# A change to a kernel

A Trainium2 kernel in raw Bass. Each change is traced through the code before it is run; then its result is given, and at the end why.

## The inputs

The reference program's inputs, by name, type and shape:

~~~text
x: float32 [64, 32, 512]
cond_128: float32 [64, 128]
fside_S_0: float32 [32]
L0_cond_W0: float32 [128, 128]
L0_cond_b0: float32 [128]
L0_cond_W1: float32 [128, 128]
L0_cond_b1: float32 [128]
L0_cond_W2: float32 [128, 8]
L0_cond_b2: float32 [8]
L0_cond_weight: float32 [8, 32, 32, 1]
L0_cond_bias_k: float32 [8, 32]
L0_attn_in_proj_w: float32 [10304, 512]
L0_attn_conv_weight: float32 [6144, 4]
L0_attn_conv_bias: float32 [6144]
L0_attn_dt_bias: float32 [64]
L0_attn_A_log: float32 [64]
L0_attn_D: float32 [64]
L0_attn_norm_weight: float32 [4096]
L0_attn_out_proj_w: float32 [512, 4096]
L0_cond2_weight: float32 [32, 8, 9]
L0_cond2_c_weight: float32 [32, 128]
L0_ffn_weight: float32 [512, 512]
L0_ffn_bias: float32 [512]
L0_ffn_centroids: float32 [64, 512]
L0_ffn_assignments: int32 [512]
~~~

## The kernel

This version passes the check below. Parts that the changes do not touch are left out, as marked.

~~~python
from contextlib import ExitStack
import concourse.bass as bass
from concourse import mybir
from concourse.alu_op_type import AluOpType as ALU
F32 = mybir.dt.float32
FR = mybir.dt.float32r
I32 = mybir.dt.int32
ACT = mybir.ActivationFunctionType
AX = mybir.AxisListType
NT = 16
NS = 32
XP = 520
# ... lines 13 to 18 left out
class Queue:
    def __init__(self, book, step=1):
        self.items, self.book = [], book
    def wait(self, kind, key):
        self.items.append(("wait", kind, key))
    def op(self, fn, kind=None, key=None, step=1):
        if kind is not None:
            events = self.book.setdefault(kind, {})
            assert key not in events, (kind, key)
            events[key] = (len(events) + 1) * step
        self.items.append(("op", fn, kind, step))
# ... lines 30 to 41 left out
def adaln_attn_ffn_kernel(nc, x, emb, gin, b2, wbank, biask, w_in, w_dt, w_out, prm, cst, cw4, ctxw,
                          w_ffn, b_ffn, asg, x2s, out):
    ctx = ExitStack()
    with ctx:
        def sb(name, shape, dt=F32):
            return ctx.enter_context(nc.sbuf_tensor(name, shape, dt))
        acc = sb("acc", [128, NT, XP])
        xh = sb("xh", [128, 4, 1024], FR)
        xl = sb("xl", [128, 4, 1024], FR)
# ... lines 51 to 87 left out
        rs = sb("rs", [128, 4])
        mh = sb("mh", [128, 2])
        C = sb("C", [128, C_END])
        P = sb("P", [128, P_END])
        AW = sb("AW", [128, NT, 32])
# ... lines 93 to 99 left out
        cxb = sb("cxb", [128, NT])
# ... lines 101 to 103 left out
        PS = ctx.enter_context(nc.psum_tensor("PS", [128, 8, 512], F32))
        PP, PT, PG, PY, PO = (0, 1, 4), 2, 3, (5, 6), (7, 7, 5, 6)
        SEG = (7, 6)
        TB = (PT, PO[2], PT, PO[0])
# ... lines 108 to 123 left out
        for T in range(4):
            sp.op(lambda e, T=T: e.dma_start(acc[:, T, 4:516], x[T]), f"ld_x0{T}", 0, 16)
# ... lines 126 to 131 left out
        for c in range(1, 4):
            sp.op(lambda e, c=c: e.dma_start(acc[:, 4 * c:4 * c + 4, 4:516], x[4 * c:4 * c + 4].rearrange("t p d -> p t d")),
# ... lines 134 to 148 left out
        def split_w_hi(u, m):
            q = 10 * u + m
            act.wait(f"ld_w{q % RW}", (u, m))
            if u >= 1:
                act.wait("proj", (2 * u - 1, m))
            act.op(lambda e: e.copy(wh[:, m, :], rw[:, q % RW, :]), "w_hi", (u, m))
        def split_w_lo(u, m):
            q = 10 * u + m
            pool.wait("w_hi", (u, m))
            pool.op(lambda e: e.tensor_tensor(wl[:, m, :], rw[:, q % RW, :], f(wh[:, m, :]), ALU.subtract), "w_lo", (u, m))
        def split_o_hi(u, j):
            q, c = 4 * u + j, P_NW + 4 * (u % 8) + j
            act.wait(f"ld_o{q % RO}", (u, j))
            if u >= 1:
                act.wait("O", (2 * u - 1, 3))
            act.op(lambda e: e.mul(oh[:, j, :], ro[:, q % RO, :], P[:, c:c + 1]), "o_hi", (u, j))
        def split_o_lo(u, j):
            q, c = 4 * u + j, P_NW + 4 * (u % 8) + j
            dve.wait("o_hi", (u, j))
            dve.op(lambda e: e.scalar_tensor_tensor(out=ol[:, j, :], in0=ro[:, q % RO, :], scalar=P[:, c:c + 1],
                                                    in1=f(oh[:, j, :]), op0=ALU.mult, op1=ALU.subtract), "o_lo", (u, j))
# ... lines 170 to 173 left out
        def keep_busy(times):
            pe.wait("ones", 0)
            for _ in range(times):
                pe.op(lambda e: e.matmul(PS[:, PP[0], :], yh[:, 0, 0:128], yh[:, 0, :], start=True, stop=True))
        act.wait("mh", 0)
        act.op(lambda e: e.activation(s4[:, 7:8], mh[:, 0:1], ACT.Gelu), "table", 0)
        dve.op(lambda e: e.memset(acc[:, :, 0:4], 0.0), "pad", 0)
        dve.op(lambda e: e.memset(acc[:, :, 516:520], 0.0), "pad", 1)
# ... lines 182 to 262 left out
        def side_inputs():
            dve.wait("ld_c4", 0)
            dve.op(lambda e: e.tensor_tensor(w4[:, :, :].rearrange("p q o -> p (q o)"), y[:, 1, 0:96], C[:, C_WM:C_WM + 96],
                                             ALU.mult), "w4", 0)
            cxt = yq[:, 128:192].rearrange("p (t b) -> p t b", b=4)
            dve.wait("cx", 0)
            dve.op(lambda e: e.tensor_tensor(cxt, PS[:, PG, 128:192].rearrange("p (t b) -> p t b", b=4),
                                             bc(C[:, C_B4:C_B4 + 4].rearrange("p (o b) -> p o b", o=1), 128, 16, 4), ALU.mult),
                   "cxm", 0)
            dve.wait("cxm", 0)
            dve.op(lambda e: e.tensor_reduce(yq[:, 192:208], cxt, AX.X, ALU.add), "cxm", 1)
            dve.wait("cxm", 1)
            dve.op(lambda e: e.tensor_scalar(cxb[:, :], yq[:, 192:208], P[:, P_FS:P_FS + 1], None, ALU.add), "cxm", 2)
# ... lines 276 to 287 left out
        def X_bank(T):
            return (PT, PO[0], PY[1], PP[2], PY[0], PO[0], PY[1], PY[0])[T] if T < 8 else PT
# ... lines 290 to 302 left out
        def X_pe(T, free):
# ... lines 304 to 315 left out
            for k in range(4):
                fn = lambda e, k=k: e.matmul(PS[:, bank, 128 * k:128 * k + 128], acc[:, T, 4 + 128 * k:132 + 128 * k],
                                             bd, start=False, stop=(k == 3))
                pe.op(fn, "X", T) if k == 3 else pe.op(fn)
        def X_split(T, dst_h=None):
# ... lines 321 to 325 left out
            dve.op(lambda e: e.tensor_tensor(xl[:, :, a:a + 128], src, f(xh[:, :, a:a + 128]), ALU.subtract), "xl", T)
        def D_bank(b):
            return PT
        def D_pe(b, free):
            a = 512 * (b % 2)
            pe.wait("wd", 0)
            pe.wait("wdl", 0)
            pe.wait("xl", 4 * b + 3)
            for w in free:
                pe.wait(*w)
            n = 0
            for k in range(4):
                for w, v in ((wdh, xh), (wdh, xl), (wdl, xh)):
                    fn = lambda e, k=k, w=w, v=v, n=n: e.matmul(PS[0:64, D_bank(b), :], w[:, 64 * k:64 * k + 64],
                                                                v[:, k, a:a + 512], start=(n == 0), stop=(n == 11))
                    pe.op(fn, "D", b) if n == 11 else pe.op(fn)
                    n += 1
        def D_chain(b):
# ... lines 344 to 346 left out
            def step(fn):
                if count[0]:
                    dve.wait("dch", (b, count[0] - 1))
                dve.op(fn, "dch", (b, count[0]))
# ... lines 351 to 362 left out
                                                       ACT.Relu, bias=bias), "dre", (b, r))
                act.wait("dv", (b, 1))
                act.op(lambda e: e.activation(x, da[:, :], ACT.Exp, scale=-1.0), "de", b)
            def add_two():
                dve.wait("de", b)
                step(lambda e: e.tensor_scalar(da[:, :], x, 2.0, None, ALU.add))
            def plus_max():
                dve.wait("dre", (b, 1))
                step(lambda e: e.scalar_tensor_tensor(out=dr[:, :], in0=dr[:, :], scalar=2.0, in1=d, op0=ALU.mult, op1=ALU.add))
            def last():
                dve.wait("al", 1)
                dve.wait("dch", (b, count[0] - 1))
                dve.op(lambda e: e.tensor_scalar(da[:, :], dr[:, :], scol[:, :], -120.0, ALU.mult, ALU.max), "dsp", b)
            fns = [lambda e: e.reciprocal(dr[:, :], da[:, :]),
                   lambda e: e.tensor_tensor(da[:, :], x, dr[:, :], ALU.mult),
                   lambda e: e.tensor_tensor(x, da[:, :], da[:, :], ALU.mult),
                   lambda e: e.tensor_scalar(dr[:, :], x, ATANH[4], None, ALU.mult)]
            fns += [lambda e, c=c: e.scalar_tensor_tensor(out=dr[:, :], in0=dr[:, :], scalar=c, in1=x, op0=ALU.add, op1=ALU.mult)
                    for c in ATANH[3:0:-1]]
            fns.append(lambda e: e.scalar_tensor_tensor(out=x, in0=dr[:, :], scalar=ATANH[0], in1=x, op0=ALU.add, op1=ALU.mult))
            fns.append(lambda e: e.scalar_tensor_tensor(out=dr[:, :], in0=x, scalar=1.0, in1=da[:, :], op0=ALU.add, op1=ALU.mult))
            return [first, add_two] + [lambda fn=fn: step(fn) for fn in fns] + [plus_max, last]
        def DT_pe(b, free):
            pe.wait("dsp", b)
            for w in free:
                pe.wait(*w)
            for i, src in enumerate((dr[:, 0:128], dr[:, 128:256], da[:, 0:128], da[:, 128:256])):
                fn = lambda e, i=i, src=src: e.transpose(PS[:, SEG[0], 128 * i:128 * i + 128], src, ident)
                pe.op(fn, "DT", b) if i == 3 else pe.op(fn)
        def DT_split(b):
            a = 4 * (b % 2)
            turned = lambda t: t[:, a:a + 4, :].rearrange("p (r i) c -> p i r c", r=2)
            dt, av_ = (PS[:, SEG[0], k:k + 256].rearrange("p (i r c) -> p i r c", i=2, r=2) for k in (0, 256))
            act.wait("DT", b)
            act.op(lambda e: e.copy(turned(dtt), dt), "dtt", b)
            act.op(lambda e: e.copy(turned(ah), av_), "ah", b)
            dve.wait("ah", b)
# ... lines 400 to 406 stand in the diff
            return n // 16, (n % 16) // 2, n % 2
        def proj(n, m):
            half, g, tb = who(n)
            u, q, a = n // 2, 10 * n + m, 512 * (n % 2)
            pe.wait("w_hi", (u, m))
            pe.wait("w_lo", (u, m))
            pe.wait("xl", 4 * (2 * half + tb) + 3)
            if q >= 3:
                pn, pm_ = divmod(q - 3, 10)
                if pm_ < 6:
                    pe.wait("tap", (pn, pm_, 2))
                else:
                    pe.wait("ev", (pn, pm_))
            elif q == 2:
                pe.wait("xl", 3)
            bank = PP[q % 3]
            i = 0
            for k in range(4):
                for w, v in ((wh, xh), (wh, xl), (wl, xh)):
                    fn = lambda e, k=k, w=w, v=v, i=i: e.matmul(PS[:, bank, :], w[:, m, 128 * k:128 * k + 128],
                                                                v[:, k, a:a + 512], start=(i == 0), stop=(i == 11))
                    pe.op(fn, "proj", (n, m)) if i == 11 else pe.op(fn)
                    i += 1
        def evac(n, m):
            half, g, tb = who(n)
            q = 10 * n + m
            bank = PP[q % 3]
            act.wait("proj", (n, m))
            if m < 6:
                z = 6 * n + m
                if z >= 2:
                    act.wait("silu", divmod(z - 2, 6))
                c = 6 * g + m
                if z == 0:
                    act.wait("mx", 1)
                    act.wait("wd", 0)
# ... lines 443 to 445 left out
                act.op(lambda e: e.activation(cb[:, z % 2, :], PS[:, bank, :], ACT.Identity, bias=P[:, P_CB + c:P_CB + c + 1],
                                              scale=P[:, P_CW + 4 * c + 3:P_CW + 4 * c + 4]), "ev", (n, m))
            else:
                act.wait(*(("yg", (n - 1, 3)) if n >= 1 else ("mxp", (3, 1))))
                act.op(lambda e: e.activation(gate[:, m - 6, :], PS[:, bank, :], ACT.Silu), "ev", (n, m))
        def taps(n, m):
            half, g, tb = who(n)
            z, c = 6 * n + m, 6 * g + m
            cv = cb[:, z % 2, :].rearrange("p (s t) -> p s t", t=32)
            pv = PS[:, PP[(10 * n + m) % 3], :].rearrange("p (s t) -> p s t", t=32)
            dve.wait("ev", (n, m))
            for i, d in enumerate((1, 2, 3)):
                w = P[:, P_CW + 4 * c + 3 - d:P_CW + 4 * c + 4 - d]
                dve.op(lambda e, d=d, w=w: e.scalar_tensor_tensor(out=cv[:, :, d:32], in0=pv[:, :, 0:32 - d], scalar=w,
                                                                  in1=cv[:, :, d:32], op0=ALU.mult, op1=ALU.add),
                       "tap", (n, m, i))
                if i < 2:
                    dve.wait("tap", (n, m, i))
        def silu(n, m):
            z = 6 * n + m
            act.wait("tap", (n, m, 2))
            if m < 2:
                if n >= 1:
                    act.wait("G", n - 1)
                dst = (Bs, Cs)[m]
            else:
                if n >= 1:
                    act.wait("T", (n - 1, 3))
                    act.wait("xsd", (n - 1, 3))
                else:
                    act.wait("mxp", (1, 1))
                dst = xs[:, m - 2, :]
            act.op(lambda e: e.activation(dst, cb[:, z % 2, :], ACT.Silu), "silu", (n, m))
        def xsd_op(n, j):
            half, g, tb = who(n)
            act.wait("silu", (n, 2 + j))
            act.wait(*(("y", (n - 1, 3)) if n >= 1 else ("mxp", (3, 1))))
            c = P_D + 4 * g + j
            act.op(lambda e: e.mul(xsd[:, j, :], xs[:, j, :], P[:, c:c + 1]), "xsd", (n, j))
        def av(n):
            half, g, tb = who(n)
            b = 2 * half + tb
            pool.wait("dtt", b)
            pool.wait("ah", b)
            pool.wait("alo", b)
            if n >= 1:
                pool.wait("O", (n - 1, 3))
            for src, dst, kind in ((ah, avh, "avh"), (al, avl, "avl")):
                pool.op(lambda e, src=src, dst=dst: e.tensor_tensor(
                    dst.rearrange("p (i h t) -> p i h t", i=4, h=8),
                    bc(f(src[:, 4 * tb:4 * tb + 4, 8 * g:8 * g + 8]).rearrange("p i (h o) -> p i h o", o=1), 128, 4, 8, 32),
                    bc(C[:, C_V:C_V + 32].rearrange("p (a b t) -> p a b t", a=1, b=1), 128, 4, 8, 32), ALU.mult), kind, n)
        def seg(n):
            pe.wait("avh", n)
            pe.wait("avl", n)
            pe.wait("uf", 1)
            if n == 0:
                pe.wait("alo", 0)
            for r in range(2):
                if r == 0 and n - 1 in block_at:
                    pe.wait("ah", block_at[n - 1])
                    pe.wait("alo", block_at[n - 1])
                if n >= 1:
                    pe.wait("acc", (n - 1, 1 + 2 * r))
                else:
                    pe.wait("xl", 5 + r)
                pe.op(lambda e, r=r: e.matmul(PS[:, SEG[r], :], uf[:, :], avh[:, 512 * r:512 * r + 512], start=True, stop=False))
                pe.op(lambda e, r=r: e.matmul(PS[:, SEG[r], :], uf[:, :], avl[:, 512 * r:512 * r + 512], start=False, stop=True),
                      "seg", (n, r))
        def expo(n):
            for r in range(2):
                act.wait("seg", (n, r))
                if n >= 1:
                    act.wait("M", (n - 1, 3))
                act.op(lambda e, r=r: e.activation(Lt[:, 512 * r:512 * r + 512], PS[:, SEG[r], :], ACT.Exp), "L", (n, r))
        def A(n, i):
            a = 128 * i
            if i == 0 and n in block_at:
                pe.wait("dre", (block_at[n], 1))
            if i == 0:
                for m in range(6):
                    pe.wait("silu", (n, m))
                if n >= 1:
                    pe.wait("dtx", (n - 1, 2))
                else:
                    pe.wait("alo", 0)
            elif i == 1:
                pe.wait(*(("acc", (n - 1, 2)) if n >= 1 else ("xl", 7)))
            elif i == 2:
                pe.wait("dtx", (n, 0))
            else:
                pe.wait("L", (n, 0))
            for j in range(4):
                fn = lambda e, j=j: e.transpose(PS[:, TB[i], 128 * j:128 * j + 128], xs[:, j, a:a + 128], ident)
                pe.op(fn, "T", (n, i)) if j == 3 else pe.op(fn)
        def G_all(n):
            pe.wait("silu", (n, 0))
            pe.wait("silu", (n, 1))
            pe.wait(*shared[0])
            shared[0] = ("Gm", n)
            for i in range(4):
                for q in range(4):
                    a = 128 * i + 32 * q
                    fn = lambda e, i=i, q=q, a=a: e.matmul(PS[32 * q:32 * q + 32, PG, 32 * i:32 * i + 32], Bs[:, a:a + 32],
                                                           Cs[:, a:a + 32], start=True, stop=True)
                    pe.op(fn, "G", n) if i == 3 and q == 3 else pe.op(fn)
        def G_mask(n):
            dve.wait("G", n)
            if n >= 1:
                dve.wait("M", (n - 1, 3))
            dve.op(lambda e: e.tensor_tensor(
                gmt[:, :, :].rearrange("p i (q t) -> p i q t", q=2),
                bc(PS[:, PG, 0:128].rearrange("p (i o t) -> p i o t", i=4, o=1), 128, 4, 2, 32),
                bc(C[:, C_GM:C_GM + 64].rearrange("p (o q t) -> p o q t", o=1, q=2), 128, 4, 2, 32), ALU.mult), "Gm", n)
        def A_dve(n, i):
            half, g, tb = who(n)
            z, r = 4 * n + i, i % 2
            dve.wait("T", (n, i))
            dve.wait("dtt", 2 * half + tb)
            if z >= 2:
                dve.wait("Y", divmod(z - 2, 4))
            dve.op(lambda e: e.tensor_tensor(
                dtx[:, r, :].rearrange("p (h c) -> p h c", h=8), PS[:, TB[i], :].rearrange("p (h c) -> p h c", h=8),
                bc(dtt[:, 4 * tb + i, 8 * g:8 * g + 8].rearrange("p (h o) -> p h o", o=1), 128, 8, 64), ALU.mult), "dtx", (n, i))
        def M_dve(n, i):
            r = i % 2
            if i >= 2 or n >= 1:
                dve.wait("Y", divmod(4 * n + i - 2, 4))
            dve.wait("L", (n, i // 2))
            dve.wait("Gm", n)
            dve.op(lambda e: e.tensor_tensor(
                Mb[:, r], bc(Lt[:, 256 * i:256 * i + 256].rearrange("p (h o t) -> p h o t", h=8, o=1), 128, 8, 2, 32),
                bc(gmt[:, i, :].rearrange("p (o q t) -> p o q t", o=1, q=2), 128, 8, 2, 32), ALU.mult), "M", (n, i))
        def Y(n, i):
# ... lines 580 to 584 left out
            if i == 0:
                pe.wait("L", (n, 1))
                pe.wait("dtx", (n, 1))
                if n >= 1:
                    pe.wait("acc", (n - 1, 3))
                else:
                    pe.wait("xl", 7)
            for h in range(8):
                for q in range(2):
                    c, p = 64 * (h % 2), slice(64 * q, 64 * q + 64)
                    fn = lambda e, h=h, q=q, c=c, p=p: e.matmul(
                        PS[c:c + 64, PY[q], 256 * r + 64 * (h // 2):256 * r + 64 * (h // 2) + 64],
                        dtx[p, r, 64 * h:64 * h + 64], Mb[p, r, h], start=True, stop=True)
                    pe.op(fn, "Y", (n, i)) if h == 7 and q else pe.op(fn)
        def y_dve(n, i):
            z, r, a = 4 * n + i, i % 2, 128 * i
            dve.wait("Y", (n, i | 1))
# ... lines 602 to 614 left out
            for m in range(6, 10):
                dve.wait("ev", (n, m))
# ... lines 617 to 621 left out
        def y_act(n, i):
            z, r = 4 * n + i, i % 2
            act.wait("y", (n, i))
            if z == 0:
                act.wait("cxm", 2)
            if z >= 1:
                act.wait("ys1", divmod(z - 1, 4))
            act.op(lambda e: e.activation(yq[:, :], y[:, r, :], ACT.Square), "yq", (n, i))
            act.wait("yg", (n, i))
            act.wait("seg", (n, 1))
            if z >= 2:
                act.wait("O", divmod(z - 2, 4))
            act.op(lambda e: e.copy(yh[:, r, :], yg[:, :]), "yh", (n, i))
        def y_pool(n, i):
            z, r = 4 * n + i, i % 2
            pool.wait("yq", (n, i))
            if z >= 1:
                pool.wait("ys2", divmod(z - 1, 4))
            pool.op(lambda e: e.tensor_tensor(ysum[:, :], yq[:, 0:256], yq[:, 256:512], ALU.add), "ys1", (n, i))
            pool.wait("ys1", (n, i))
            if n >= 1:
                pool.wait("S", (n - 1, summed(n - 1, i)))
            pool.op(lambda e: e.tensor_tensor(yss[:, i, :], ysum[:, 0:128], ysum[:, 128:256], ALU.add), "ys2", (n, i))
            pool.wait("yh", (n, i))
            pool.op(lambda e: e.tensor_tensor(yl[:, r, :], yg[:, :], f(yh[:, r, :]), ALU.subtract), "yl", (n, i))
        def S(n, tiles):
            last = (n, tiles[-1])
            pe.wait("ys2", last)
            pe.wait(*shared[0])
            shared[0] = ("var", last)
            for i in tiles:
                fn = lambda e, i=i: e.matmul(PS[:, PG, 256 + i:257 + i], yss[:, i, :], C[:, C_ONE:C_ONE + 1], start=True, stop=True)
                pe.op(fn, "S", last) if i == tiles[-1] else pe.op(fn)
        def rstd(n, tiles):
            a, b, last = tiles[0], tiles[-1] + 1, (n, tiles[-1])
            dve.wait("S", last)
            if n >= 1:
                dve.wait("rs", (n - 1, summed(n - 1, tiles[-1])))
            dve.op(lambda e: e.tensor_scalar(vr[:, a:b], PS[:, PG, 256 + a:256 + b], 1.0 / 512.0, 1e-5, ALU.mult, ALU.add), "var", last)
            pool.wait("var", last)
            pool.wait("mh", 0)
# ... lines 663 to 668 stand in the diff
            pe.wait("yl", (n, i))
            pe.wait("o_lo", (u, 3))
# ... lines 671 to 683 stand in the diff
        def add_out(n, i):
            half, g, tb = who(n)
            T, r = 8 * half + 4 * tb + i, i % 2
            dve.wait("O", (n, i))
            dve.wait("rs", (n, summed(n, i)))
# ... lines 689 to 695 stand in the diff
        mixing_weights_part(0, 1)
        bias_split()
        X_dve(0)
        mixing_weights_part(1, 4)
        keep_busy(6)
        X_dve(1)
        for T in range(4):
            X_pe(T, [("mx", 1)] if T else [("sx", 0)])
            keep_busy((4, 1, 1, 0)[T])
            if T == 0:
                X_split(0)
                X_dve(2)
                split_w_hi(0, 0)
            if T == 1:
                X_dve(3)
                dt_weights()
            if T >= 1:
                X_split(T)
                split_w_hi(0, T)
        keep_busy(4)
        pool.wait("bd", 3)
        for T in range(4):
            split_w_lo(0, T)
        mixing_weights_pool(1)
        decay_rates()
        pace0 = (0, 4, 3, 3, 3, 0, 0, 1, 4, 4)
        pace = (0, 0, 1, 1, 3, 0, 0, 1, 4, 4)
        block_at = {0: 1, 15: 2, 16: 3}
        def X_tile(T, n):
            free = [{4: ("mx", 0), 5: ("xl", 1), 6: ("xl", 2), 7: ("xl", 4)}.get(T, ("xl", T - 1))]
            if n >= 1:
                free.append(("dtx", (n - 1, 3)))
            X_pe(T, free)
# ... lines 729 to 739 stand in the diff
                    X_dve(5)
                if n + 1 in block_at and n >= 1 and m in (6, 7):
                    X_dve(4 * block_at[n + 1] + m - 6)
# ... lines 743 to 755 stand in the diff
                        y_pool(n - 1, i)
                    if m <= 1:
                        A_dve(n - 1, m + 2)
# ... lines 759 to 804 stand in the diff
                    DT_pe(0, [("xl", 5)])
                    DT_split(0)
                if n - 1 in block_at and m == 5:
                    assert not chain
                    DT_pe(block_at[n - 1], [("acc", (n - 1, 1))])
                    DT_split(block_at[n - 1])
                if b is not None:
                    if 1 <= m - lag <= 4:
                        X_tile(4 * b + m - 1 - lag, n)
                    if m == 6:
                        D_pe(b, [("xl", 4 * b + 3)])
                        chain.extend(D_chain(b))
                if prev:
# ... lines 818 to 824 stand in the diff
                if prev:
                    for i in at("O"):
                        O(n - 1, i)
# ... lines 828 to 851 stand in the diff
        def store_x2(T):
            sp.wait(*last_acc(T))
            sp.wait("pad", 1)
            sp.op(lambda e: e.dma_start(x2s[T], acc[:, T, :]), f"sx{T // 4}", T, 16)
        def G_of(T):
            w = (wh, wl)[(T % 4) // 2][:, :, :].rearrange("p a b -> p (a b)").bitcast(F32)
            return w[:, 2068 * (T % 2):2068 * (T % 2) + 2068].rearrange("p (b c) -> p b c", b=4)
        def load_G(T):
            sp.wait(f"sx{T // 4}", 4 * (T // 4) + 3)
            if T < 4:
                sp.wait("proj", (end_n, 4 if T % 2 == 0 else 8))
            else:
                sp.wait("cv", T - 4)
            for j in range(4):
                src = bass.AP(x2s.tensor, T * 128 * XP + j, [[XP, 32], [32 * XP, 4], [1, 517]])
                sp.op(lambda e, j=j, src=src: e.dma_start(G_of(T)[32 * j:32 * j + 32], src), f"ld_G{T % 4}", (T, j), 16)
        xhf = xh[:, :, :].rearrange("p a b -> p (a b)")
        xlf = xl[:, :, :].rearrange("p a b -> p (a b)")
        fh = xhf[:, 0:2304].rearrange("p (k c) -> p k c", k=4)
        fl = xlf[:, 0:2304].rearrange("p (k c) -> p k c", k=4)
        rwf = rw[:, :, :].rearrange("p a b -> p (a b)")
        rof = ro[:, :, :].rearrange("p a b -> p (a b)")
        raws = (rwf[:, 0:576], rwf[:, 576:1152], rof[:, 0:576], rwf[:, 0:576])
        bB = pb[:, :]
        asi, asf, ohf = xs[0:64, 2, :].bitcast(I32), xs[0:64, 3, :], Lt[0:64, 0:512]
        LATE, APART = 10, 2
        def x3_slot(high, T):
            if T < LATE:
                return (xhf if high else xlf)[:, 2304 + 512 * (T % 3):2816 + 512 * (T % 3)]
            if T < LATE + 4:
                return (oh if high else ol)[:, T - LATE, :]
            return (yh if high else yl)[:, T - LATE - 4, :]
        for u in range(16):
            if u == 0:
                for m in range(early, 10):
                    load_w(0, m)
            for j in range(4):
# ... lines 889 to 906 left out
        sp.wait("silu", (end_n, 5))
        sp.op(lambda e: e.dma_start(bB, b_ffn), "ld_bf", 0, 16)
        sp.wait("T", (end_n, 3))
        for j in range(4):
            sp.wait("xsd", (end_n, j))
        sp.op(lambda e: e.dma_start(asi, asg), "ld_as", 0, 16)
        for T in range(8, 12):
            store_x2(T)
        def weights2(k):
            act.wait(f"ld_f{k}", 0)
            act.wait("proj", (end_n, 9))
            act.op(lambda e: e.copy(fh[:, k, :], raws[k]), "fh", k)
            pool.wait("fh", k)
            pool.op(lambda e: e.tensor_tensor(fl[:, k, :], raws[k], f(fh[:, k, :]), ALU.subtract), "fl", k)
        def one_hot():
            dve.wait("ld_as", 0)
            dve.op(lambda e: e.tensor_copy(asf, asi), "oh0", 0)
            dve.wait("oh0", 0)
            dve.wait("M", (end_n, 3))
            dve.op(lambda e: e.tensor_scalar(ohf, asf, C[0:64, C_IOTA:C_IOTA + 1], None, ALU.is_equal), "oh1", 0)
            dve.op(lambda e: e.memset(pmx[:, :], 0.0), "pm", -1)
        spots = [big[:, 2048 + 512 * T:2560 + 512 * T] for T in range(14)] + [dtx[:, 0, :], dtx[:, 1, :]]
        qs = sb("qs", [128, NT])
        def conv2(T):
            bank = PP[T % 2]
# ... lines 932 to 934 left out
            else:
                pe.wait("ev", (end_n, 8 + T))
            G = G_of(T)
            for q, off in enumerate((0, 4, 5)):
                for b in range(4):
                    fn = lambda e, q=q, b=b, off=off: e.matmul(PS[32 * b:32 * b + 32, bank, :], w4[:, q, :],
                                                               G[:, b, off:off + 512], start=(q == 0), stop=(q == 2))
                    pe.op(fn, "cv", T) if (q == 2 and b == 3) else pe.op(fn)
        def x3_act(T):
# ... lines 944 to 946 left out
            else:
                act.wait("T", (end_n, 3))
            act.op(lambda e: e.activation(xs[:, T % 2, :], PS[:, PP[T % 2], :], ACT.Identity, bias=cxb[:, T:T + 1]), "x3", T)
        def turn(T):
# ... lines 951 to 953 left out
            else:
                pe.wait("dtx", (end_n, 3))
            for k in range(4):
                fn = lambda e, k=k: e.transpose(PS[:, PT, 128 * k:128 * k + 128], xs[:, T % 2, 128 * k:128 * k + 128], ident)
                pe.op(fn, "xt", T) if k == 3 else pe.op(fn)
        def x3_split(T):
            act.wait("xt", T)
            if T >= LATE:
                act.wait("O", (end_n, 3))
# ... lines 963 to 967 left out
        FB = ((SEG[0], PP[2]), PY)
        def ffn_bank(T, c):
            if c == 0 and T >= LATE + 2:
                return (PP[0], PP[1], FB[0][1], FB[1][1])[T - LATE - 2]
            return FB[T % 2][c]
        def ffn(T, c):
# ... lines 974 to 982 left out
            else:
                pe.wait("acc", (end_n, 1) if T == 0 else (end_n, 3))
            q = 0
            for k in range(4):
                for v, w in ((True, fh), (True, fl), (False, fh)):
                    fn = lambda e, k=k, v=v, w=w, q=q: e.matmul(
                        PS[:, bank, 0:288], x3_slot(v, T)[:, 128 * k:128 * k + 128],
                        w[:, k, 288 * c:288 * c + 288], start=(q == 0), stop=(q == 11))
                    pe.op(fn, "ff", (T, c)) if q == 11 else pe.op(fn)
                    q += 1
        def dense(T, c):
            a, b = ((0, 288), (288, 512))[c]
            dve.wait("ff", (T, c))
            if T == 0:
                dve.wait("yh", (end_n, 3))
                dve.wait("Y", (end_n, 3))
# ... lines 999 to 1001 left out
        def ffn_ops(T):
# ... lines 1003 to 1008 left out
            if T >= 1:
                dve.wait("fn", T - 1)
# ... lines 1011 to 1013 left out
            dve.op(lambda e: e.tensor_scalar(nm, s4[:, 0:1], -10.0, None, ALU.mult), "fn", T)
            act.wait("fn", T)
            if T >= 2:
                act.wait("pm", T - 2)
                act.wait("qm", T - 2)
            act.op(lambda e: e.activation(ex[:, r, :], lgt, ACT.Exp, bias=nm, scale=10.0, accum_out=sx), "se", T)
            dve.wait("ld_bf", 0)
            if T < LATE:
                dense(T, 0)
            dense(T, 1)
            dve.op(lambda e: e.reciprocal(rc, sx), "frc", T)
            dve.wait("frc", T)
            dve.op(lambda e: e.tensor_scalar(ex[:, r, :], ex[:, r, :], rc, None, ALU.mult), "pp", T)
            dve.wait("pp", T)
            dve.wait("pm", T - 1)
            dve.op(lambda e: e.tensor_tensor(pmx[:, :], pmx[:, :], ex[:, r, :], ALU.max), "pm", T)
            dve.op(lambda e: e.tensor_reduce(s4[:, 1:2], ex[:, r, :], AX.X, ALU.max), "qm", T)
            dve.wait("qm", T)
            dve.op(lambda e: e.tensor_scalar(qs[:, T:T + 1], s4[:, 1:2], 0.01, None, ALU.is_gt), "q", T)
            dve.wait("q", T)
            if T >= LATE:
                return
            if T < APART:
                dve.op(lambda e: e.tensor_scalar(d, d, qs[:, T:T + 1], None, ALU.mult), "res", T)
                return
            dve.op(lambda e: e.scalar_tensor_tensor(out=d, in0=d, scalar=qs[:, T:T + 1], in1=acc[:, T, 4:516],
                                                    op0=ALU.mult, op1=ALU.add), "res", T)
        def second(step):
            if step < NT:
                conv2(step)
                x3_act(step)
            if 1 <= step <= NT:
                turn(step - 1)
                x3_split(step - 1)
            if 2 <= step <= NT + 1:
                ffn(step - 2, 1)
                if step - 2 < LATE:
                    ffn(step - 2, 0)
                ffn_ops(step - 2)
            if step == 5:
                for T in range(12, 16):
# ... lines 1055 to 1064 stand in the diff
        pe.op(lambda e: e.transpose(PS[0:64, PT, 0:128], pmx[:, :], ident), "pt", 0)
        dve.wait("pt", 0)
        dve.op(lambda e: e.tensor_reduce(sm[:, 40:41], PS[0:64, PT, 0:128], AX.X, ALU.max), "cs", 0)
        dve.wait("cs", 0)
        dve.op(lambda e: e.tensor_scalar(csel, bc(sm[:, 40:41], 64, 128), 0.01, None, ALU.is_gt), "cs", 1)
        pe.wait("cs", 1)
        pe.wait("oh1", 0)
        pe.wait("var", (end_n, 3))
        pe.op(lambda e: e.matmul(PS[:, PG, :], csel, ohf, start=True, stop=True), "rsel", 0)
        pe.op(lambda e: e.matmul(PS[:, PT, :], csel, ohf, start=True, stop=True), "rsel2", 0)
        for T in range(LATE + 1, NT):
            ffn(T, 0)
        rsel = PS[:, PG, :]
        last_store = [0]
        def stored(T, kind):
            last_store[0] = T
            sp.wait(kind, T)
            sp.op(lambda e: e.dma_start(out[T], acc[:, T, 4:516]), "st", T, 16)
        def finish(T):
            dve.wait("rsel", 0)
            dve.wait("res", T)
            dve.wait(f"sx{T // 4}", 4 * (T // 4) + 3)
            dve.op(lambda e: e.copy_predicated(acc[:, T, 4:516], rsel.bitcast(I32), spots[T]), "fin", T)
            stored(T, "fin")
        def finish_late(T):
            d = spots[T]
            dense(T, 0)
            dve.wait("rsel", 0)
            dve.wait("dn", (T, 0))
            dve.op(lambda e: e.scalar_tensor_tensor(out=d, in0=d, scalar=qs[:, T:T + 1], in1=rsel, op0=ALU.mult, op1=ALU.mult), "sel", T)
            pool.wait("sel", T)
            pool.wait(f"sx{T // 4}", 4 * (T // 4) + 3)
            pool.op(lambda e: e.tensor_tensor(acc[:, T, 4:516], acc[:, T, 4:516], d, ALU.add), "add", T)
            stored(T, "add")
        def finish_apart(T):
            d = spots[T]
            pool.wait("rows", 0)
# ... lines 1102 to 1105 left out
            pool.op(lambda e: e.tensor_tensor(acc[:, T, 4:516], acc[:, T, 4:516], d, ALU.add), "add", T)
# ... lines 1107 to 1109 left out
        act.wait("yg", (end_n, 3))
# ... lines 1111 to 1117 left out
        for T in range(LATE, NT):
# ... lines 1119 to 1129 left out
def kernel(x, cond_128, fside_S_0, L0_cond_W0, L0_cond_b0, L0_cond_W1, L0_cond_b1, L0_cond_W2, L0_cond_b2,
# ... lines 1131 to 1136 left out
    A = np.asarray
    cat = np.concatenate
    xa = A(x).reshape(16, 128, 512)
    embT = A(cond_128).T
    gin = cat([A(L0_cond_W0), A(L0_cond_W1), embT, A(L0_cond_W2)], axis=1)
    b2 = np.tile(A(L0_cond_b2)[None, :], (64, 1))
    wbank = np.tile(A(L0_cond_weight)[..., 0].transpose(2, 1, 0).reshape(32, 256), (4, 1))
    wi = A(L0_attn_in_proj_w)
# ... lines 1145 to 1151 left out
    w_out = A(L0_attn_out_proj_w).T.reshape(32, 128, 512)
    cw, cb = A(L0_attn_conv_weight), A(L0_attn_conv_bias)
# ... lines 1154 to 1158 left out
    Dp = np.repeat(A(L0_attn_D), 64).reshape(32, 128).T
    nw = A(L0_attn_norm_weight).reshape(32, 128).T
    dtb = np.tile(A(L0_attn_dt_bias), 2)[:, None]
    alog = np.tile(A(L0_attn_A_log), 2)[:, None]
    prm = cat([cwp, cbp, Dp, nw, A(L0_cond_b0)[:, None], A(L0_cond_b1)[:, None], dtb, alog, np.tile(A(fside_S_0), 4)[:, None]], axis=1)
# ... lines 1164 to 1181 left out
    w2 = A(L0_cond2_weight)
    wt = np.tile(w2.transpose(1, 2, 0), (4, 1, 1))
    cw4 = np.concatenate([np.stack([wt[:, j], wt[:, 4 + j], wt[:, 8]], axis=1) for j in range(4)]).reshape(128, 96)
    ctxw = np.tile(A(L0_cond2_c_weight).T, (1, 4))
    w_ffn = cat([A(L0_ffn_weight).T, A(L0_ffn_centroids).T], axis=1).reshape(4, 128, 576)
    b_ffn = np.tile(cat([A(L0_ffn_bias), np.zeros(64, np.float32)])[None, :], (128, 1))
    asg = np.tile(A(L0_ffn_assignments)[None, :], (64, 1))
    arrays = dict(x=xa, emb=embT, gin=gin, b2=b2, wbank=wbank, biask=A(L0_cond_bias_k), w_in=w_in, w_dt=w_dt, w_out=w_out,
# ... lines 1190 to 1201 left out
~~~

## The check

Each version is built for the chip and then run in the instruction-level simulator with its race detector on. The run must end, and the outputs must be finite and agree with the reference within bounds. A version can fail by a data race, a semaphore race, a deadlock, NaN or inf, wrong values, a read of memory that it has not written, or a refusal by the build. The simulator fills memory that was never written with NaN and refuses most reads of bytes that still belong to an earlier tile. The race detector takes semaphore waits and drains, with what follows from them, as order. Queue order serves between TensorE's matmuls and transposes, except in the row-tile case below; on another engine it does not order a compute instruction's write after an earlier compute instruction's read, whatever the distance. It also counts as data races, when nothing orders them, two engines on one PSUM bank and 32-partition quadrant, reads included; two matmuls from different row tiles of one tiling mode into one bank and quadrant; and two Pool instructions in which different Q7 cores both read or both write the same 16 partitions, the cores being counted from each operand's start partition. A wait on an engine's compute instruction covers its earlier compute instructions. Most reads of SBUF or PSUM bytes last written under another tensor's name are refused, padding included.

## Change 1, to the kernel above

~~~diff
--- before.py
+++ after.py
@@ -400,7 +400,7 @@
             dve.op(lambda e: e.tensor_tensor(turned(al), av_, f(turned(ah)), ALU.subtract), "alo", b)
         shared = [("mx", 3)]
         def sums(n):
-            return ((0,), (1, 2), (3,)) if n < NS - 1 else ((0,), (1,), (2,), (3,))
+            return ((0,), (1, 2), (3,)) if n < NS - 1 else ((0, 1), (2, 3))
         def summed(n, i):
             return next(g[-1] for g in sums(n) if i in g)
         def who(n):
@@ -663,6 +663,8 @@
             if n >= 1:
                 pool.wait("acc", (n - 1, tiles[-1]))
             pool.op(lambda e: e.tensor_tensor(rs[:, a:b], vr[:, a:b], bc(mh[:, 0:1], 128, b - a), ALU.pow), "rs", last)
+        def O_bank(n, i):
+            return PP[2] if (n, i) == (NS - 1, 1) else PO[i]
         def O(n, i):
             z, r, u = 4 * n + i, i % 2, n // 2
             pe.wait("yh", (n, i))
@@ -671,13 +673,13 @@
             if i == 0:
                 pe.wait("dtx", (n, 3))
             elif i == 1:
-                pe.wait("acc", (n, 0))
+                pe.wait(*(("acc", (n, 0)) if n < NS - 1 else ("ev", (n, 7))))
             else:
                 pe.wait("y", (n, 3))
             q = 0
             for j in range(4):
                 for v, w in ((yh, oh), (yh, ol), (yl, oh)):
-                    fn = lambda e, j=j, v=v, w=w, q=q: e.matmul(PS[:, PO[i], :], v[:, r, 128 * j:128 * j + 128], w[:, j, :],
+                    fn = lambda e, j=j, v=v, w=w, q=q: e.matmul(PS[:, O_bank(n, i), :], v[:, r, 128 * j:128 * j + 128], w[:, j, :],
                                                                 start=(q == 0), stop=(q == 11))
                     pe.op(fn, "O", (n, i)) if q == 11 else pe.op(fn)
                     q += 1
@@ -689,7 +691,7 @@
             dve.wait("X", T)
             if n >= 2 and g >= 1:
                 dve.wait("acc", (n - 2, i))
-            dve.op(lambda e: e.scalar_tensor_tensor(out=acc[:, T, 4:516], in0=PS[:, PO[i], :], scalar=rs[:, i:i + 1],
+            dve.op(lambda e: e.scalar_tensor_tensor(out=acc[:, T, 4:516], in0=PS[:, O_bank(n, i), :], scalar=rs[:, i:i + 1],
                                                     in1=acc[:, T, 4:516], op0=ALU.mult, op1=ALU.add), "acc", (n, i))
         dve.wait("ld_wb", 0)
         dve.wait("mx", 0)
@@ -729,11 +731,11 @@
             X_split(T)
         chain = []
         def stage(n):
-            real, prev = n < NS, n >= 1
+            prev = n >= 1
             b = block_at.get(n)
             if n == 0:
                 chain.extend(D_chain(0))
-            for m in range(10 if real else 7):
+            for m in range(10):
                 lag = 1
                 if n == 0 and m == 1:
                     X_dve(4)
@@ -743,13 +745,13 @@
                 if b is not None and m in (3, 4):
                     X_dve(4 * b + m - 1)
                 if prev:
-                    when = dict(O=(1, 3, 4, 5), acc=(2, 5, 5, 6)) if real else dict(O=(1, 2, 3, 4), acc=(2, 3, 4, 5))
+                    when = dict(O=(1, 3, 4, 5), acc=(2, 5, 5, 6))
                     at = lambda kind: [i for i in range(4) if when[kind][i] == m]
                     for tiles in sums(n - 1):
                         if when["acc"][tiles[-1]] == m:
                             rstd(n - 1, tiles)
                     for i in {0: (0,), 1: (1,), 3: (2, 3)}.get(m, ()):
-                        if i == 2 and real:
+                        if i == 2:
                             G_mask(n)
                         y_dve(n - 1, i)
                         y_act(n - 1, i)
@@ -759,46 +761,44 @@
                         M_dve(n - 1, m + 2)
                     for i in at("acc"):
                         add_out(n - 1, i)
-                if real:
-                    if m == 3 and not prev:
-                        G_mask(n)
-                    if m == 6:
-                        av(n)
-                        if n == 0:
-                            side_inputs()
-                    if m == 8:
-                        A_dve(n, 0)
-                        A_dve(n, 1)
-                    if m == 9:
-                        M_dve(n, 0)
-                        M_dve(n, 1)
+                if m == 3 and not prev:
+                    G_mask(n)
+                if m == 6:
+                    av(n)
+                    if n == 0:
+                        side_inputs()
+                if m == 8:
+                    A_dve(n, 0)
+                    A_dve(n, 1)
+                if m == 9:
+                    M_dve(n, 0)
+                    M_dve(n, 1)
                 for _ in range((pace0 if n == 0 else pace)[m]):
                     if chain:
                         chain.pop(0)()
-                if real:
-                    proj(n, m)
-                    if n == 0 and m == 0:
-                        D_pe(0, [("xl", 0)])
-                    evac(n, m)
-                    if n == 0 and m < 6:
-                        split_w_hi(0, m + 4)
-                        split_w_lo(0, m + 4)
-                    if m < 6:
-                        taps(n, m)
-                    if 1 <= m <= 6:
-                        silu(n, m - 1)
-                    if m == 6:
-                        xsd_op(n, 0)
-                        xsd_op(n, 1)
-                    if m in (7, 8):
-                        xsd_op(n, m - 5)
-                    if n % 2 == 0 and 5 <= m <= 8:
-                        split_o_hi(n // 2, m - 5)
-                    if n % 2 == 0 and m >= 6:
-                        split_o_lo(n // 2, m - 6)
-                    if n % 2 == 1 and n < NS - 1:
-                        split_w_hi(n // 2 + 1, m)
-                        split_w_lo(n // 2 + 1, m)
+                proj(n, m)
+                if n == 0 and m == 0:
+                    D_pe(0, [("xl", 0)])
+                evac(n, m)
+                if n == 0 and m < 6:
+                    split_w_hi(0, m + 4)
+                    split_w_lo(0, m + 4)
+                if m < 6:
+                    taps(n, m)
+                if 1 <= m <= 6:
+                    silu(n, m - 1)
+                if m == 6:
+                    xsd_op(n, 0)
+                    xsd_op(n, 1)
+                if m in (7, 8):
+                    xsd_op(n, m - 5)
+                if n % 2 == 0 and 5 <= m <= 8:
+                    split_o_hi(n // 2, m - 5)
+                if n % 2 == 0 and m >= 6:
+                    split_o_lo(n // 2, m - 6)
+                if n % 2 == 1 and n < NS - 1:
+                    split_w_hi(n // 2 + 1, m)
+                    split_w_lo(n // 2 + 1, m)
                 if n == 0 and m in (2, 3):
                     mixing_weights_pool(m)
                 if n == 0 and m == 5:
@@ -818,7 +818,7 @@
                     if m == 2:
                         Y(n - 1, 2)
                         Y(n - 1, 3)
-                if real and m == 2:
+                if m == 2:
                     G_all(n)
                 if n == 0 and m == 5:
                     context_pe()
@@ -828,24 +828,16 @@
                         for tiles in sums(n - 1):
                             if tiles[-1] == i:
                                 S(n - 1, tiles)
-                if real:
-                    if m == 7:
-                        seg(n)
-                        expo(n)
-                        A(n, 0)
-                        A(n, 1)
-                    if m == 9:
-                        A(n, 2)
-                        A(n, 3)
-                        Y(n, 0)
-                        Y(n, 1)
-                if n == NS:
-                    if m == 4:
-                        one_hot()
-                    if m <= 3:
-                        weights2(m)
-                    if m >= 2:
-                        second(m - 2)
+                if m == 7:
+                    seg(n)
+                    expo(n)
+                    A(n, 0)
+                    A(n, 1)
+                if m == 9:
+                    A(n, 2)
+                    A(n, 3)
+                    Y(n, 0)
+                    Y(n, 1)
         end_n = NS - 1
         def last_acc(T):
             return ("acc", (16 * (T // 8) + 14 + (T // 4) % 2, T % 4))
@@ -1055,10 +1047,45 @@
                     store_x2(T)
             if step + 4 < NT:
                 load_G(step + 4)
-        for n in range(NS + 1):
+        def last_products():
+            n = end_n
+            second(0)
+            y_dve(n, 0)
+            y_act(n, 0)
+            y_pool(n, 0)
+            for i in (2, 3):
+                A_dve(n, i)
+                M_dve(n, i)
+                if i == 2:
+                    y_dve(n, 1)
+            y_act(n, 1)
+            weights2(0)
+            y_pool(n, 1)
+            for i in (2, 3):
+                y_dve(n, i)
+                y_act(n, i)
+                y_pool(n, i)
+            for k in (1, 2, 3):
+                weights2(k)
+            O(n, 0)
+            Y(n, 2)
+            Y(n, 3)
+            O(n, 1)
+            S(n, (0, 1))
+            O(n, 2)
+            O(n, 3)
+            S(n, (2, 3))
+            for tiles in sums(n):
+                rstd(n, tiles)
+                for i in tiles:
+                    add_out(n, i)
+        for n in range(NS):
             stage(n)
-        for step in range(5, NT + 2):
+        last_products()
+        for step in range(1, NT + 2):
             second(step)
+            if step == 3:
+                one_hot()
         ffn(LATE, 0)
         pe.wait("pm", NT - 1)
         pe.wait("x3l", NT - 1)
~~~

### Trace

1. Hunks in order.
- `sums`: for n = 31 the groups become (0,1),(2,3); keys of "S", "var", "rs" become (31,1),(31,3).
- `O_bank`: O(31,1) moves from bank 7 to PP[2] = 4.
- `O`: for (31,1) the wait ("acc",(31,0)) becomes ("ev",(31,7)).
- `add_out` reads `O_bank`.
- `stage`: `real` goes; stage(32) disappears with its y, A_dve, M_dve, Y, O, S, rstd, add_out of n = 31, `one_hot`, `weights2`, `second(0..4)`.
- `last_products` reissues those in a new order; `second(1..17)` follows; `one_hot` comes after step 3.

2. Stages 0 to 31 had `real` true, so their queues are unchanged; `sums(n - 1)` there reaches only n-1 = 30. Events are numbered per kind in call order, and each kind in the tail stays on one engine in index order: "O" 0,1,2,3, "Y" 2,3, "acc" 0..3, "fh" 0..3. The resolution of waits to values is in lines 30 to 41, left out. Forward waits exist already: `y_dve(n-1, 0)` waits ("Y",(n,1)), and at m = 1 `M_dve` is issued before its Y.

3. New queue order in the tail.
PE: conv2(0), O0, Y2, Y3, O1, S(0,1), O2, O3, S(2,3), conv2(1), turn(0).
DVE: y0, A_dve2, M2, y1, A_dve3, M3, y2, y3, var(0,1), acc0, acc1, var(2,3), acc2, acc3.
ACT: x3_act(0), y_act0, y_act1, fh0, y_act2, y_act3, fh1..3.
Pool: y_pool0, fl0, y_pool1, y_pool2, y_pool3, fl1..3, rs(31,1), rs(31,3).

4. Is there a cycle?
conv2(0) waits ("ev",(31,8)) and presumably its G loads; `load_G(0)` waits ("proj",(31,4)) and the stores of tiles 0 to 3, all from earlier stages. The place of load_G(0..3) on SP is left out.
x3_act(0) waits ("T",(31,3)), issued in stage 31.
O0 waits yh(31,0), yl(31,0), dtx(31,3). On DVE, y0, A_dve2, M2, y1, A_dve3 wait on Y(31,1), Y(31,0), T, L, Gm, all stage 31. Lines 602 to 614 of `y_dve` hold further waits, left out; `yg` is a single buffer, and a wait of y1 on yh(31,0) and yl(31,0) would be met by y_act0 and y_pool0, which need nothing after O0.
y2 waits Y(31,3), behind O0 on PE; A_dve3 and M3 precede y2 on DVE, so Y3 can run.
O1 waits yh(31,1): y_act1 waits ys1(31,0), O(30,3), both earlier. yl(31,1) comes from y_pool1, behind fl0. fl0 waits fh0, which follows y_act1 on ACT and waits "ld_f0" and proj(31,9). The issue of ld_f0 on SP is left out; the printed SP waits near it are on silu, T, xsd of n = 31 and acc of n = 30 (`last_acc(8..11)` = 16+14+0).
O2 waits yh(31,2), which waits O(31,0), and y(31,3). DVE reaches y3 before any var or acc. O3's yh(31,3) waits O(31,1).
S(0,1) waits ys2(31,1) and shared[0] = ("var",(30,3)); S(2,3) waits ys2(31,3) and var(31,1). var(31,1) follows y3 on DVE, and y3 needs at most ACT and Pool work on tile 2, which depends on O0 only.
rs(31,1) sits behind fl1..3. fh3 uses `raws[3]` = `raws[0]`, so ld_f3 must follow fl0; its SP lines are unseen. No printed wait closes a cycle.

5. Bank 4 for O(31,1). Last proj writes: q = 310+m, bank PP[q % 3]: m = 7 gives 317 % 3 = 2, bank 4; m = 8 gives bank 0; m = 9 gives bank 1. For m = 7 only `evac` reads (taps stop at m = 5). `pe.wait("ev",(31,7))` orders O1 after that read; earlier taps readers were waited by proj(31,7) through ("tap",(31,4,2)).
Next writer: ffn(1,0)? FB[0] = (7, 4), FB[1] = (5, 6). `second` issues ffn(T,1) first: ffn(0,1) writes bank 4, last read by acc(31,1). Printed: `pe.wait("acc", (end_n, 1) if T == 0 else (end_n, 3))`. That covers acc0 and acc1, hence bank 4 and bank 7 for ffn(0,0). The branch condition, lines 974 to 982, is left out; the T == 0 case shows it serves the first tiles.

6. Bank 7 for O0. Earlier users: seg(31,0), read by L(31,0); A(31,3), TB[3] = 7, waiting L(31,0) and read by A_dve3. O0 waits dtx(31,3). Its reader acc0 waits O(31,0). With O1 moved off, no PE write hits bank 7 until ffn(0,0). Dropping ("acc",(31,0)) therefore exposes nothing.

7. Banks 5 and 6. O0 precedes Y2, a different bank. Y2, Y3 (r = 0, 1) overwrite columns read by y0 and y1; the waits are in lines 580 to 584, left out. y1 precedes M3 on DVE but follows M2. In stages, y1 came after M2 as well (m = 0: y0, A2, M2; m = 1: y1, A3, M3), and the DVE sequence here is identical to that: a wait of Y on M(31,3) or y(31,1) covers it. O2 (bank 5) and O3 (bank 6) wait y(31,3), the last reader. acc2 reads bank 5 after O(31,2) while O3 writes bank 6. ffn(1,·) waits acc(31,3).

8. Bank PG = 3. S(0,1) writes columns 256, 257. Was Gm(31), reader of the bank, finished? shared[0] is var(30,3), issued on DVE at m = 6 of stage 31, after G_mask at m = 3; the wait covers it. var(31,1) reads after S(31,1); S(2,3) waits var(31,1); "rsel" waits ("var",(31,3)), a key that still exists. `vr[:, 0:2]` is rewritten after `dve.wait("rs",(30, summed(30,1)=2))`, which on Pool covers rs(30,0). `vr[:, 2:4]` waits rs(30,3). `rs[:, 0:2]` waits acc(30,1), `rs[:, 2:4]` acc(30,3). `yss[:, i]` writes wait S(30, 0/2/2/3). add_out waits rs(31,1),(31,1),(31,3),(31,3), all produced. S waits ys2 of the last tile, covering the earlier on Pool.

9. second(0) moved early. conv2(0) writes bank 0 after ev(31,8). x3_act(0) writes `xs[:, 0]`, read by the transposes (wait T(31,3)) and by xsd(31,0), an earlier ACT read. Is that write-after-read ordered? Printed route: A(31,3) does not wait on xsd, but it waits L(31,0), an ACT instruction issued at m = 7, after xsd(31,0) at m = 6. So T(31,3) implies xsd(31,0) completed. For T = 1, xsd(31,1) is also from m = 6. `cxb` was written in stage 0, and ACT waited cxm 2 at z = 0.
turn(0) writes bank 2 after dtx(31,3), covering A_dve2's read.

10. weights2. `fh` overlays `xh`, read by proj and D_pe; `act.wait("proj",(31,9))` covers both on PE. `fl` waits fh. ffn's wait on fl is left out.

11. one_hot after step 3. `asf` = `xs[0:64, 3]` follows ld_as, which waited T(31,3) and xsd(31,0..3). `ohf` in `Lt` waits M(31,3). "pm" -1 is now booked after pm(0) and pm(1)? second(2) runs ffn_ops(0), second(3) ffn_ops(1); only then comes one_hot. Formerly one_hot (m = 4) preceded second(2).

12. Following that on DVE. ffn_ops(0): `dve.wait("pm", T - 1)` = ("pm", -1), then the op "pm" 0. Booking order is now pm0 = 1, pm1 = 2, pm(-1) = 3. The DVE queue holds this wait in step 2, while the memset that raises the count to 3 stands later in the same queue, after step 3, as do pm0 and pm1. The semaphore is 0 and only DVE increments it. DVE blocks; ACT, PE and SP stall behind it. Had the value been looked up at the call, a missing key would stop the build, but forward waits in step 2 and SP's `last_acc` waits show deferred lookup is in use: in the old stage, y_dve(n-1,2) came after its Y, yet the SP code waits on silu(31,5) before `stage` is called.

13. Weighing. Steps 4 to 10 found no printed race ahead of ffn_ops(0); several waits there are unseen. The self-wait on ("pm",-1) is certain on every schedule and blocks before `pmx` is read unwritten. The run is expected to hang on DVE in second(2).

Verdict before the run: it deadlocks (chance of passing: 3 in 100).

### Result

The version deadlocked.

~~~text
DeadlockException: Deadlock detected!
simulate(): machine quiescent with 48 timeline(s) still parked — deadlock:
  core 0 I-11857: parked on SemWait { wait: SyncWait { sync_type: semaphore, id: 209, ant_name: Some("s_x3l"), wait_mode: sem_ge_imm, wait_value: Some(3), wait_reg: None }, receive_overhead_ns: 29 }
  core 0 I-11875: p
~~~

## Trying a fix

Step 12 found it. The cut message shows I-11857 parked on s_x3l for 3, likely x3_split(2), issued in step 3 behind the blocked ("pm", -1) wait of ffn_ops(0). The repair must book and run one_hot's memset before second(2); step 1 does so, after the last accumulations.

~~~diff
--- before.py
+++ after.py
@@ -1085,5 +1085,5 @@
         for step in range(1, NT + 2):
             second(step)
-            if step == 3:
+            if step == 1:
                 one_hot()
         ffn(LATE, 0)
~~~

With one_hot() after second(1), the memset is booked as the first "pm" event and precedes ffn_ops(0) on DVE. Its waits on ld_as and M(31,3) depend only on the main stages and on Y(31,1), so they should close no cycle. The risk is a hidden race or cycle in the reordered tail, where several waits of conv2, ffn, y_dve and the SP loads are left out. The old order also had one_hot before second(2), which favours a pass. Chance of passing: 82 in 100.

The patched version passed the check.

The patched version passed (it was not run on a chip), so the patch cures the deadlock. It does not confirm the likely reading of `s_x3l`, which rests on left-out lines. The forecast's "depend only on the main stages and on Y(31,1)" is false: M(31,3) is queued on DVE in `last_products`, behind `y_dve(n, 0)` and `y_dve(n, 1)`. The comparison loses its place after step 3; moving the memset alone would keep it there, untested.

## Why change 1 failed

The deciding rule comes from the code: an event must be queued ahead of a wait on it in the same engine's queue. Before the change, `one_hot()` at m == 4, just before `second(m - 2)`, kept the memset ahead of that wait.

A chip would hang too (not run): the Trainium skill, PSUM — Partial Sum Buffer, states that VectorE's queue is strict FIFO.

The trace in hindsight. Step 12 decided it, and its reading of the ("pm", -1) wait holds.

Step 2 is false in "`y_dve(n-1, 0)` waits ("Y",(n,1))": the key is (n-1, 1), issued at m == 9 of the previous stage, so it is not a forward wait. Its second example shows none either: `M_dve(n - 1, 3)` at m == 1 waits on ("Y", (n-1, 1)), which was also issued in the previous stage. Its "each kind in the tail stays on one engine in index order" is false for "pm": as step 11 shows, key -1 is booked after 0 and 1. Step 4's "which depends on O0 only" is false too: the ACT and Pool work on tile 2 also waits on y(31,2), hence on Y(31,3), and on Pool it stands behind fl0. Step 12's other evidence for deferred lookup, SP's wait on silu (31, 5), holds.

The deadlock at run time settles that the builder resolves keys late and does not stop on a key booked after its wait. Steps 4, 5, 7 and 10 rested on left-out lines (`load_G` and `ld_f` placement, the waits of `Y` and `ffn`). The patched version keeps `last_products` unchanged and passes, which settles those for the checker.

To carry over. When a call is moved later in a raw Bass schedule, list every event it produces, initialising memsets included, and find the first wait on each key, including computed keys such as `T - 1` at T = 0. A wait queued ahead of its producer on the same engine never clears.
